# Two cross-attention layers with a tanh FFN and a quantised gated FFN

A Trainium2 kernel in raw Bass, and a series of changes to it. Each change is traced through the code, then its result is given.

The attention phase runs 96 units per batch element (16 heads for each of four tiles in layer 0, then 8 heads for each in layer 1) as a software pipeline: in slot s PE, ACT and DVE handle unit s and lagged units, then, like Pool, the side jobs that `schedule` put in `AT[s]`. PE computes scores, transposes probabilities and multiplies by the values; DVE takes the row maximum and the low half, ACT the exponential and the high half, and Pool does updates and the low parts of splits. Side jobs normalise a tile, split it into parts in `parts["q"]` or `parts["k"]`, and transpose four head groups through two shared PSUM banks, a emptied by ACT and d by DVE one slot later. Engines are ordered by counting semaphores, whose targets come from unit numbers, tile numbers or a job's position in `JOBS`. Later phases compute the quantised gate, up and down products.

## The inputs

The reference program's inputs, by name, type and shape:

~~~text
x: float32 [8, 512, 512]
ctx_2048: float32 [8, 512, 1024]
itok_Bx1_68_817: int32 [8, 1]
mask_BxS2_ik0: int32 [8, 512]
g_xattn: float32 [2]
g_ffn: float32 [2]
L0_xattn_b: float32 [512]
L0_ffn_weight: float32 [512, 512]
L0_ffn_aux_weight1: float32 [512, 512]
L0_ffn_aux_weight2: float32 [512, 512]
L0_ffn_bias: float32 [512]
L1_xattn_b: float32 [1]
L1_ffn_w_gate: float32 [1536, 512]
L1_ffn_w_up: float32 [1536, 512]
L1_ffn_w_down: float32 [512, 1536]
~~~

## The kernel

This version passes the check below. Parts that the changes do not touch are left out, as marked.

~~~python
from contextlib import ExitStack
import concourse.bass as bass
import numpy as np
from concourse import mybir
F32 = mybir.dt.float32
F32R = mybir.dt.float32r
BF16 = mybir.dt.bfloat16
F16 = mybir.dt.float16
I32 = mybir.dt.int32
I16 = mybir.dt.int16
U16 = mybir.dt.uint16
ALU = mybir.AluOpType
ACT = mybir.ActivationFunctionType
AX = mybir.AxisListType
RMAX = bass.bass_isa.ReduceOp.max
P = 128
B, S, D = 8, 512, 512
T = S // P
C = D // P
H0, H1 = 16, 8
DH0, DH1 = D // H0, D // H1
G = H0 // 4
OFF = 8
EPS = 1e-5
MASK0, MASK1 = 1e12, 1e30
BIG = 3e38
SEGMENTS = [(layer, t) for layer in (0, 1) for t in range(T)]
UNITS = [(k, layer, t, h) for k, (layer, t) in enumerate(SEGMENTS) for h in range(H1 if layer else H0)]
NU = len(UNITS)
START = {seg: next(u for u, x in enumerate(UNITS) if x[0] == k) for k, seg in enumerate(SEGMENTS)}
END = {seg: START[seg] + (H1 if seg[0] else H0) for seg in SEGMENTS}
LAG_T, LAG_LO, LAG_PV = 2, 3, 4
ST = 3 * DH0
NORMS = ("q", "f", "y")
Q_SCALE = (-DH0 ** -0.5, -DH1 ** -0.5)
class Held:
    def __init__(self, sem):
        self.act, self.dve, self.pool, self.sp = (sem("held_" + e) for e in ("act", "dve", "pool", "sp"))
def bank_of(what):
    if what[0].endswith("_turn") and what[0] != "f_turn":
        return "ad"[what[2] % 2]
    if what[0] == "f_turn":
        return "a"
    return "d" if what[0] == "f_mm" and what[2] == 1 else None
def holds(what):
    return "d" if what[0] == "f_mm" else bank_of(what)
def schedule():
    at = {}
    def free_from(slot, bank):
        while any(holds(w) == bank for k in (-1, 0, 1) for w in at.get(slot + k, [])):
            slot += 1
        return slot
    def put(slot, *what):
        at.setdefault(slot, []).append(what)
    def norm(slot, j, t):
        put(slot, "norm", j, t)
        put(slot + 1, "norm2", j, t)
        put(slot + 2, "xn", j, t)
    def queries(slot, t, turn):
        norm(slot, "q", t)
        put(slot + 3, "q_split", t)
        for g in range(G):
            turn = free_from(turn, "ad"[g % 2])
            put(turn, "q_turn", t, g)
    for t in range(T):
        e = END[0, t] + LAG_PV
        put(e, "end0", t)
        norm(e + 2, "f", t)
        put(e + 5, "f_turn", t)
        put(e + 6, "f_mm", t, 0)
        put(e + 7, "f_mm", t, 1)
        put(e + 9, "f_out", t)
        e = END[1, t] + LAG_PV
        put(e, "end1", t)
        norm(e + 2, "y", t)
        put(e + 6, "y_out", t)
    for t, slot in enumerate((2, 13, 29, NU - 9)):
        queries(slot, (0, t), slot + 5)
    for t in range(T):
        slot = END[0, t] + LAG_PV + (11 if t else 17)
        queries(slot, (1, t), max(slot + 5, END[1, t - 2] - 1 if t >= 2 else 0))
    put(30, "bias")
    slot = 0
    for kc in range(T):
        slot = max(16 + 16 * kc, slot + 1)
        put(slot, "kv_split", kc)
        for g in range(G):
            slot = free_from(slot + (0 if g else 6), "ad"[g % 2])
            put(slot, "k_turn", kc, g)
    for slot, jobs in at.items():
        for w in jobs:
            if w[0] == "q_turn":
                layer, t = w[1]
                assert slot <= (START[1, t] if layer else START[0, t + 1] if t + 1 < T else NU) - 2, w
    for jobs in at.values():
        used = [holds(w) for w in jobs if holds(w)]
        assert len(used) == len(set(used)), jobs
    return at
AT = schedule()
JOBS = [w for s in sorted(AT) for w in AT[s]]
WRAP = max(AT) + 2 - NU
assert all(w[0] in ("end1", "y_out") or w[1] == "y" for s, jobs in AT.items() if s >= NU - 1 for w in jobs)
PROLOGUE = [("bias",)]
for _kc in range(T):
    PROLOGUE += [("kv_split", _kc)] + [("k_turn", _kc, g) for g in range(G)]
PROLOGUE += [("norm", "q", (0, T - 1)), ("norm2", "q", (0, T - 1)), ("xn", "q", (0, T - 1)), ("q_split", (0, T - 1))] + [("q_turn", (0, T - 1), g) for g in range(G)]
def number(want):
    return tuple({w: n for n, w in enumerate(w for w in jobs if want(w))} for jobs in (PROLOGUE, JOBS))
BANK_NO = {k: number(lambda w: bank_of(w) == k) for k in "ad"}
NORM_NO = {j: number(lambda w: w[:2] == ("norm", j)) for j in NORMS}
KV_NO = number(lambda w: w[0] == "kv_split")
BIAS_NO = number(lambda w: w[0] == "bias")
def emptying_at(slot):
    return [w for w in AT.get(slot - 1, []) if bank_of(w)]
def others_at(slot):
    return [w for w in AT.get(slot, []) if not bank_of(w)]
class Place:
    def __init__(self, pair=None, par=0):
        self.pair, self.par = pair, par
        self.bi = None if pair is None else 2 * pair + par
        self.next_par = 0 if pair is None else 1 - par
        self.next_b = 0 if pair is None else (2 * pair + 1 if par == 0 else (2 * pair + 2) % B)
    def count(self, numbers, what, each=1, more=0):
        pre, per = numbers
        if self.bi is None:
            return OFF + each * pre[what] + more
        return self.bi * (each * len(per)) + each * (len(pre) + per[what]) + more + OFF
    def unit(self, u):
        return self.bi * NU + (u + 1 + OFF)
    def nth(self, per, k):
        return self.bi * per + (k + OFF)
def run_slots(eng, slot):
    def batch(now, after):
        for s in range(WRAP, NU):
            slot(s, now, None)
        for s in range(WRAP):
            slot(s, after, now)
    for s in range(WRAP):
        slot(s, Place(0, 0), None)
    with eng.Fori(0, B // 2 - 1) as pair:
        batch(Place(pair, 0), Place(pair, 1))
        batch(Place(pair, 1), Place(pair + 1, 0))
    pair = B // 2 - 1
    batch(Place(pair, 0), Place(pair, 1))
    batch(Place(pair, 1), None)
def units_at(s, now, before, lag=0):
    place, u = (now, s - lag) if s >= lag else (before, s - lag + NU)
    return [(place, u)] if place else []
def steps_at(s, now, before, jobs_at=lambda s: AT.get(s, [])):
    return [(before, w) for w in jobs_at(s + NU) if before] + [(now, w) for w in jobs_at(s) if now]
def tile_of_q0(place, t):
    return (place.par, t + 1) if t + 1 < T else (place.next_par, 0)
def fold_weights(nc, sb, sem, dram, banks, ident, w_ffn):
    w_in = [sb(f"w_in{k}", [P, C, D], F32) for k in range(4)]
    w_leftT = sb("w_leftT", [P, C, P], F32)
    loaded = sem("w_loaded")
    turned = sem("w_turned")
    done = sem("w_done")
    moved = sem("w_moved")
    def pe_program(pe):
        pe.wait_ge(loaded, 16 * 4)
        for n in range(2 * C):
            left, right = (w_in[1], w_in[2]) if n < C else (w_in[0], w_in[3])
            if n:
                pe.wait_ge(moved, 2 * n - 1)
            for c in range(C):
                last = nc.tensor.transpose(banks[0][:, P * c:P * c + P], left[:, n % C, P * c:P * c + P], ident[:, :])
            last.then_inc(turned, 1)
            pe.wait_ge(moved, 2 * n + 1)
            for c in range(C):
                last = nc.tensor.matmul(banks[1][:, :], w_leftT[:, c, :], right[:, c, :], start=(c == 0), stop=(c == C - 1))
            last.then_inc(done, 1)
    def dve_program(dve):
        for n in range(2 * C):
            out = w_in[3] if n < C else w_ffn
            dve.wait_ge(turned, n + 1)
            if n:
                dve.wait_ge(done, n)
            nc.vector.tensor_copy(w_leftT[:, :, :].rearrange("p c i -> p (c i)"), banks[0][:, :]).then_inc(moved, 1)
            dve.wait_ge(done, n + 1)
            nc.vector.tensor_copy(out[:, n % C, :], banks[1][:, :]).then_inc(moved, 1)
    def sp_program(sp):
        sp.dma_start(ident[:, :], dram["ident"]).then_inc(loaded, 16)
        for k, name in ((1, "L0_ffn_aux_weight1"), (2, "L0_ffn_aux_weight2"), (0, "L0_ffn_weight")):
            sp.dma_start(w_in[k][:, :, :], dram[name].rearrange("(c p) d -> p c d", p=P)).then_inc(loaded, 16)
    def idle(_):
        pass
    return pe_program, idle, dve_program, idle, sp_program
def phase1(nc, sb, sem, held, dram, gates, banks, ident, w_ffn):
    iota = sb("iota", [P, S], F32)
    half = sb("half", [P, 1], F32)
    b0_row = sb("b0_row", [P, S], F32)
    b1_col = sb("b1_col", [P, 1], F32)
    ffn_bias = sb("ffn_bias", [P, D], F32)
    seq_i = sb("seq_i", [P, B], I32)
    seq_f = sb("seq_f", [P, B], F32)
    nbias = sb("nbias", [P, 2, 2, S], F32)
    x = sb("x", [P, 2, T, D], F32)
    kv = sb("kv", [P, 2, 2 * D], F32)
    kT = sb("kT", [P, 2, H0, S], F32R)
    v = sb("v", [P, 2, T, 3, D], BF16)
    v_rest = sb("v_rest", [P, D], F32)
    qT = [sb("q0T", [P, 2, H0, P], F32R), sb("q1T", [P, 2, H0, P], F32R)]
    parts = {j: sb("parts_" + j, [P, H0, 3, DH0], F32R) for j in ("q", "k")}
    xn = {j: sb("xn_" + j, [P, D], F32) for j in NORMS}
    stat = {j: sb("stat_" + j, [P, 6], F32) for j in NORMS}
    mv = {j: sb("mv_" + j, [P, 2], F32) for j in NORMS}
    rstd = {j: sb("rstd_" + j, [P, 4], F32) for j in NORMS}
    xnT = sb("xnT", [P, C, P], F32)
    f_out = sb("f_out", [P, D], F32)
    p = sb("p", [P, 2, S], F32)
    pT_hi = sb("pT_hi", [P, 4, S], F16)
    pT_lo = sb("pT_lo", [P, 3, S], F16)
    nmax = sb("nmax", [P, 4], F32)
    rsum = [sb("rsum0", [P, 2, H0], F32), sb("rsum1", [P, 2, H1], F32)]
    rinv = [sb("rinv0", [P, H0], F32), sb("rinv1", [P, H1], F32)]
    o_sb = [sb("o_sb0", [P, D], F32), sb("o_sb1", [P, D], F32)]
    ymax = sb("ymax", [P, T], F32)
    yall = dram["yall"]
# ... lines 220 to 248 left out
    def mask_row(par):
        return nbias[:, par, 1, :].bitcast(I32)
    N_CONSTS = 16 * 7
    def x_tile(place, j, t):
        if j == "q":
            layer, t = t
            par, t = (place.par, t) if layer else tile_of_q0(place, t)
        else:
            par = place.par
        return x[:, par, t, :]
    def emptied(what, place):
        if what[0] == "f_turn":
            return xnT[:, :, :].rearrange("p c i -> p (c i)"), misc["a"][:, :]
        kind, a, g = what
# ... lines 263 to 268 left out
    def wait_turned(eng, place, j, what):
        jobs = PROLOGUE if place.bi is None else JOBS
        turns = [w for w in jobs if w[0] == j + "_turn"]
        before = [w for w in turns if jobs.index(w) < jobs.index(what)]
        if not before and place.bi is None:
            return
        for k in "ad":
            w = [w for w in (before or turns) if bank_of(w) == k][-1]
            n = place.count(BANK_NO[k], w, 1, 1)
            eng.wait_ge(filled[k], n if before else n - len(BANK_NO[k][1]))
    def pe_job(pe, place, what):
        kind, k = what[0], bank_of(what)
        if kind in ("q_turn", "k_turn"):
            j, g = kind[0], what[2]
            if g == 0:
                no, w = (KV_NO, ("kv_split", what[1])) if j == "k" else (NORM_NO[j], ("norm", j, what[1]))
                pe.wait_ge(hi_part[j], place.count(no, w, 1, 1))
                pe.wait_ge(lo_part[j], place.count(no, w, 1, 1))
# ... lines 287 to 291 left out
            last.then_inc(filled[k], 1)
        elif kind == "f_turn":
            pe.wait_ge(normed["f"], place.count(NORM_NO["f"], ("norm", "f", what[1]), 1, 1))
            pe.wait_ge(freed["a"], place.count(BANK_NO["a"], what))
            for c in range(C):
                last = nc.tensor.transpose(misc["a"][:, P * c:P * c + P], xn["f"][:, P * c:P * c + P], ident[:, :])
            last.then_inc(filled["a"], 1)
        elif kind == "f_mm":
            if what[2] == 0:
                pe.wait_ge(freed["a"], place.count(BANK_NO["a"], ("f_turn", what[1]), 1, 1))
                pe.wait_ge(freed["d"], place.count(BANK_NO["d"], ("f_mm", what[1], 1)))
            for c in range(2 * what[2], 2 * what[2] + 2):
                last = nc.tensor.matmul(misc["d"][:, :], xnT[:, c, :], w_ffn[:, c, :], start=(c == 0), stop=(c == C - 1))
            if what[2] == 1:
                last.then_inc(filled["d"], 1)
    def pe_scores(pe, place, u):
        _, layer, t, h = UNITS[u]
        if h == 0:
            job = t if layer else t - 1
            for k, g in (("a", G - 2), ("d", G - 1)):
                if job >= 0:
                    pe.wait_ge(freed[k], place.count(BANK_NO[k], ("q_turn", (layer, job), g), 1, 1))
                else:
                    pe.wait_ge(freed[k], place.bi * len(BANK_NO[k][1]) + (len(BANK_NO[k][0]) + OFF))
# ... lines 316 to 318 left out
        stacks = [2 * h, 2 * h + 1] if layer else [h]
        for n, k in enumerate(stacks):
            last = nc.tensor.matmul(s_bank[u % 2][:, :], qT[layer][0:ST, t % 2, k, :],
                                    kT[0:ST, place.par, k, :], start=(n == 0), stop=(n == len(stacks) - 1))
        last.then_inc(s_ready, 1)
    def pe_turn(pe, place, u):
        pe.wait_ge(exp_done, place.unit(u))
        pe.wait_ge(lo_done, place.unit(u - 2))
        for c in range(T):
            last = nc.tensor.transpose(pT_bank[u % 2][:, P * c:P * c + P], p[:, u % 2, P * c:P * c + P], ident[:, :])
        last.then_inc(pT_ready, 1)
    def pe_values(pe, place, u):
# ... lines 331 to 336 left out
        terms = [(c, part, n) for c in range(T) for part, n in ((0, 0), (0, 1), (0, 2), (1, 0), (1, 1))]
        for i, (c, part, n) in enumerate(terms):
            pT = pT_lo[:, u % 3, :] if part else pT_hi[:, u % 4, :]
            last = nc.tensor.matmul(o_bank[k % 2][:, dh * h:dh * h + dh], pT[:, P * c:P * c + P],
                                    v[:, place.par, c, n, dh * h:dh * h + dh], start=(i == 0), stop=(i == len(terms) - 1))
        last.then_inc(pv_done, 1)
    def pe_program(pe):
# ... lines 344 to 348 left out
        def slot(s, now, before):
            for place, u in units_at(s, now, before):
                pe_scores(pe, place, u)
            for place, u in units_at(s, now, before, LAG_PV):
                pe_values(pe, place, u)
            for place, u in units_at(s, now, before, LAG_T):
                pe_turn(pe, place, u)
            for place, what in steps_at(s, now, before):
                pe_job(pe, place, what)
        run_slots(pe, slot)
    def act_job(act, place, what):
        kind = what[0]
        if kind == "q_split":
            act.wait_ge(normed["q"], place.count(NORM_NO["q"], ("norm", "q", what[1]), 1, 1))
            wait_turned(act, place, "q", what)
            split_high("q", xn["q"][:, :])
        elif kind == "xn":
            j, t = what[1:]
            n, what = NORM_NO[j], ("norm", j, t)
            if j in parts:
                act.wait_ge(lo_part[j], place.count(n, what))
            elif j == "f":
                act.wait_ge(filled["a"], place.count(BANK_NO["a"], ("f_turn", (t - 1) % T), 1, 1 - (len(BANK_NO["a"][1]) if t == 0 else 0)))
            else:
                act.wait_ge(y_max, place.count(n, what))
                act.wait_ge(y_store, place.bi * (16 * T) + 16 * (t + 1))
            act.wait_ge(rs_step[j], place.count(n, what, 4, 4))
            nc.scalar.activation(xn[j][:, :], x_tile(place, j, t), ACT.Identity, bias=rstd[j][:, 3:4],
                                 scale=rstd[j][:, 2:3]).then_inc(normed[j], 1)
        elif kind == "kv_split":
            kc = what[1]
            act.wait_ge(kv_in[kc % 2], kv_loaded(place, kc))
            wait_turned(act, place, "k", what)
            split_high("k", kv[:, kc % 2, 0:D])
        elif bank_of(what) == "a":
            act.wait_ge(filled["a"], place.count(BANK_NO["a"], what, 1, 1))
            if kind == "f_turn":
                act.wait_ge(filled["d"], place.count(BANK_NO["d"], ("f_mm", what[1], 1)))
            out, bank = emptied(what, place)
            nc.scalar.activation(out, bank, ACT.Copy).then_inc(freed["a"], 1)
        elif kind == "f_out":
            act.wait_ge(freed["d"], place.count(BANK_NO["d"], ("f_mm", what[1], 1), 1, 1))
            nc.scalar.activation(f_out[:, :], f_out[:, :], ACT.Tanh).then_inc(f_tanh, 1)
    def high_and_low(j):
        if j == "k":
            return parts[j][:, :, 0:2, :], parts[j][:, :, 2, :]
        return parts[j][:, :, 0:3:2, :], parts[j][:, :, 1, :]
    def split_high(j, src):
        src = src.rearrange("p (h d) -> p h d", h=H0).unsqueeze(2).broadcast_to([P, H0, 2, DH0])
        nc.scalar.activation(high_and_low(j)[0], src, ACT.Copy).then_inc(hi_part[j], 1)
    def kv_loaded(place, kc):
        n = kc // 2 + 1
        return 16 * n if place.bi is None else place.bi * 32 + 16 * (2 + n)
    def act_exp(act, place, u):
        _, layer, t, h = UNITS[u]
        act.wait_ge(max_ready, place.unit(u))
        act.wait_ge(pT_ready, place.unit(u - 2))
        if h == 0:
            act.wait_ge(end_step[layer], place.nth(3 * T, 3 * t - 3))
        nc.scalar.activation(p[:, u % 2, :], s_bank[u % 2][:, :], ACT.Exp, bias=nmax[:, u % 4:u % 4 + 1], scale=-1.0,
                             accum_out=rsum[layer][:, t % 2, h:h + 1]).then_inc(exp_done, 1)
    def act_hi(act, place, u):
        act.wait_ge(pT_ready, place.unit(u))
        act.wait_ge(pv_done, place.unit(u - 4))
        nc.scalar.activation(pT_hi[:, u % 4, :], pT_bank[u % 2][:, :], ACT.Copy).then_inc(hi_done, 1)
    def act_program(act):
# ... lines 415 to 420 left out
        def slot(s, now, before):
            for place, u in units_at(s, now, before):
                act_exp(act, place, u)
            for place, u in units_at(s, now, before, LAG_T):
                act_hi(act, place, u)
            for place, what in steps_at(s, now, before, emptying_at):
# ... lines 427 to 430 left out
    def dve_max(dve, place, u):
        _, layer, t, h = UNITS[u]
        dve.wait_ge(s_ready, place.unit(u))
        dve.wait_ge(exp_done, place.unit(u - 4))
        dve.sem_inc(held.dve, 1)
        out = s_bank[u % 2][:, :]
        nc.vector.tensor_tensor_reduce(out, out, nbias[:, place.par, layer, :], 1.0, BIG, ALU.add, ALU.min,
                                       nmax[:, u % 4:u % 4 + 1]).then_inc(max_ready, 1)
    def dve_lo(dve, place, u):
        dve.wait_ge(hi_done, place.unit(u))
        dve.wait_ge(pv_done, place.unit(u - 3))
        nc.vector.tensor_tensor(pT_lo[:, u % 3, :], pT_bank[u % 2][:, :], pT_hi[:, u % 4, :],
                                ALU.subtract).then_inc(lo_done, 1)
    def dve_job(dve, place, what):
        kind = what[0]
        if kind == "norm":
            j, t = what[1:]
            if j == "q" and t == (0, T - 1):
# ... lines 449 to 461 left out
        elif kind == "norm2":
            j, t = what[1:]
            dve.wait_ge(stats[j], place.count(NORM_NO[j], ("norm", j, t), 2, 1))
            dve.sem_inc(held.dve, 1)
            nc.vector.bn_aggr(mv[j][:, :], stat[j][:, :]).then_inc(stats[j], 1)
        elif bank_of(what) == "d" and kind != "f_mm":
            dve.wait_ge(filled["d"], place.count(BANK_NO["d"], what, 1, 1))
            out, bank = emptied(what, place)
            nc.vector.tensor_copy(out, bank).then_inc(freed["d"], 1)
        elif kind in ("end0", "end1"):
            layer, t = int(kind[3]), what[1]
            dh, heads = (DH1, H1) if layer else (DH0, H0)
            k, u = SEGMENTS.index((layer, t)), END[layer, t] - 1
            dve.wait_ge(exp_done, place.unit(u))
            nc.vector.reciprocal(rinv[layer][:, :], rsum[layer][:, t % 2, :]).then_inc(end_step[layer], 1)
# ... lines 477 to 482 left out
            nc.vector.tensor_tensor(o_sb[layer][:, :].rearrange("p (h d) -> p h d", h=heads),
                                    o_bank[k % 2][:, :].rearrange("p (h d) -> p h d", h=heads),
                                    rinv[layer][:, :].unsqueeze(2).broadcast_to([P, heads, dh]),
                                    ALU.mult).then_inc(end_step[layer], 1)
        elif kind == "f_mm" and what[2] == 1:
            dve.wait_ge(filled["d"], place.count(BANK_NO["d"], what, 1, 1))
            dve.wait_ge(f_step, place.nth(2 * T, 2 * what[1]))
            nc.vector.tensor_tensor(f_out[:, :], misc["d"][:, :], ffn_bias[:, :], ALU.add).then_inc(freed["d"], 1)
        elif kind == "y_out":
            t = what[1]
            dve.wait_ge(normed["y"], place.count(NORM_NO["y"], ("norm", "y", t), 1, 1))
            nc.vector.tensor_reduce(yall[:, bass.ds(place.bi * T + t, 1)], xn["y"][:, :], AX.X, ALU.max,
                                    apply_absolute_value=True).then_inc(y_max, 1)
        elif kind == "bias":
# ... lines 497 to 506 left out
    def dve_program(dve):
# ... lines 508 to 518 left out
        def slot(s, now, before):
            for place, u in units_at(s, now, before):
                dve_max(dve, place, u)
            for place, u in units_at(s, now, before, LAG_LO):
                dve_lo(dve, place, u)
            for place, what in steps_at(s, now, before, emptying_at):
# ... lines 525 to 528 left out
    def split_low(pool, place, j, numbers, what, src):
        pool.wait_ge(hi_part[j], place.count(numbers, what, 1, 1))
        high, low = high_and_low(j)
        nc.gpsimd.tensor_tensor(low, src.rearrange("p (h d) -> p h d", h=H0), high[:, :, 0, :].bitcast(F32),
                                ALU.subtract).then_inc(lo_part[j], 1)
    def pool_job(pool, place, what):
        kind = what[0]
        if kind == "norm2":
            j, t = what[1:]
            n, what = NORM_NO[j], ("norm", j, t)
            pool.wait_ge(stats[j], place.count(n, what, 2, 2))
            pool.wait_ge(normed[j], place.count(n, what))
# ... lines 541 to 550 left out
            nc.gpsimd.tensor_scalar(rstd[j][:, 3:4], mv[j][:, 0:1], rstd[j][:, 2:3], -1.0, ALU.mult,
                                    ALU.mult).then_inc(rs_step[j], 1)
        elif kind == "q_split":
            split_low(pool, place, "q", NORM_NO["q"], ("norm", "q", what[1]), xn["q"][:, :])
        elif kind == "kv_split":
            kc = what[1]
            pool.wait_ge(kv_in[kc % 2], kv_loaded(place, kc))
            split_low(pool, place, "k", KV_NO, what, kv[:, kc % 2, 0:D])
            vals, out = kv[:, kc % 2, D:2 * D], v[:, place.next_par, kc]
            if place.bi is not None:
                pool.wait_ge(pv_done, place.unit(-1))
# ... lines 562 to 571 left out
        elif kind in ("end0", "end1"):
# ... lines 573 to 575 left out
            nc.gpsimd.tensor_tensor(xt, xt, o_sb[layer][:, :], ALU.add).then_inc(x_step[layer], 1)
        elif kind == "f_out":
            t = what[1]
            xt = x[:, place.par, t, :]
            pool.wait_ge(f_tanh, place.nth(T, t + 1))
            pool.sem_inc(held.pool, 1)
            nc.gpsimd.tensor_scalar(f_out[:, :], f_out[:, :], gates[:, 2:3], 1.0, ALU.mult, ALU.mult).then_inc(f_step, 1)
            pool.wait_ge(f_step, place.nth(2 * T, 2 * t + 1))
            nc.gpsimd.tensor_tensor(xt, xt, f_out[:, :], ALU.add).then_inc(f_step, 1)
    def pool_program(pool):
        for s in (*rs_step.values(), *lo_part.values(), v_step, *x_step, f_step):
# ... lines 587 to 591 left out
        def slot(s, now, before):
            for place, what in steps_at(s, now, before):
                pool_job(pool, place, what)
        run_slots(pool, slot)
    def rows(ap, b):
        return ap[b].rearrange("(t p) d -> p t d", p=P)
    def spread(ap, n):
        return ap.partition_broadcast(P)
    def sp_program(sp):
# ... lines 601 to 610 left out
        sp.dma_start(mask_row(0), dram["mask_BxS2_ik0"][0].partition_broadcast(P)).then_inc(mask_in, 16)
        for kc in range(T):
            load_kv(sp, Place(), kc)
        with sp.Fori(0, B // 2) as pair:
            for par in (0, 1):
# ... lines 616 to 621 left out
                for what in JOBS:
                    if what[0] == "kv_split":
                        load_kv(sp, place, what[1])
                    elif what[0] == "y_out":
                        t = what[1]
                        sp.wait_ge(x_step[1], place.nth(T, t + 1))
                        sp.dma_start(dram["x_mid"][place.bi * T + t], x[:, par, t, :]).then_inc(x_store, 16)
                        sp.wait_ge(normed["y"], place.count(NORM_NO["y"], ("norm", "y", t), 1, 1))
                        sp.dma_start(dram["y_mid"][place.bi * T + t], xn["y"][:, :]).then_inc(y_store, 16)
        sp.wait_ge(x_store, 16 * (B * T + 1))
        sp.wait_ge(y_store, 16 * (B * T + 1))
    def load_kv(sp, place, kc):
        if place.bi is not None or kc >= 2:
            what = ("kv_split", kc)
            sp.wait_ge(hi_part["k"], place.count(KV_NO, what, 1, -1))
            sp.sem_inc(held.sp, 1)
            sp.wait_ge(v_step, place.count(KV_NO, what, 4, -4))
        sp.dma_start(kv[:, kc % 2, :], dram["ctx_2048"][place.next_b, P * kc:P * kc + P, :]).then_inc(kv_in[kc % 2], 16)
    return pe_program, act_program, dve_program, pool_program, sp_program
I = 1536
N_BLK = B * S // 512
IT = I // P
PAIRS = IT // 2
GROUPS = IT // 4
QMAX = 32767.0
WMAX = 7.0
WBLK = 32
SIG = 65536.0
ROUND = 1.5 * 2 ** 23
TINY = 1e-12
SCALARS = ("x_scale", "x_inv", "gate_scale", "gate_c", "g2_unit", "g2_scale", "g2_c", "up_scale", "up_c",
           "o_unit", "o_scale", "o_c", "out_factor")
class Turns:
# ... lines 655 to 668 left out
    def load(self, sp, n, k, source):
        sp.wait_ge(self.restored, n - 1 + OFF)
        sp.dma_start(self.raw[:, k, :], source).then_inc(self.loaded[k], 16)
    def quantise_x(self, dve, n, half_n, k, x_inv):
        dve.wait_ge(self.loaded[k], 16 * half_n + 16)
        self.nc.vector.tensor_scalar(self.raw[:, k, :], self.raw[:, k, :], x_inv[:, 0:1], ROUND,
                                     ALU.mult, ALU.add).then_inc(self.quantised, 1)
    def quantise_w(self, dve, n, half_n, n4, k):
        size, scale, inv = self.size[:, k, :], self.scale[:, k, :], self.inv[:, k, :]
        dve.wait_ge(self.loaded[k], 16 * half_n + 16)
        self.nc.vector.tensor_reduce(size, self.raw[:, k, :].rearrange("p (b w) -> p b w", w=WBLK), AX.X, ALU.max,
                                     apply_absolute_value=True).then_inc(self.w_step, 1)
        dve.wait_ge(self.restored, n - 1 + OFF)
        dve.wait_ge(self.w_step, n4 + 1 + OFF)
        self.nc.vector.tensor_scalar(scale, size, 1.0 / WMAX, TINY, ALU.mult, ALU.max).then_inc(self.w_step, 1)
        dve.wait_ge(self.w_step, n4 + 2 + OFF)
        self.nc.vector.reciprocal(inv, scale).then_inc(self.w_step, 1)
# ... lines 686 to 692 left out
    def restore_x(self, pool, n, k):
        pool.wait_ge(self.quantised, n + 1 + OFF)
        pool.wait_ge(self.turned, n - 1 + OFF)
        pool.sem_inc(self.held.pool, 1)
        self.nc.gpsimd.tensor_scalar(self.src[:, k, :], self.raw[:, k, :], -ROUND, 1.0, ALU.add,
                                     ALU.mult).then_inc(self.restored, 1)
    def restore_w(self, pool, n, k):
        pool.wait_ge(self.quantised, n + 1 + OFF)
        pool.wait_ge(self.turned, n - 1 + OFF)
        self.nc.gpsimd.tensor_tensor(self.src[:, k, :].rearrange("p (b w) -> p b w", w=WBLK),
                                     self.raw[:, k, :].rearrange("p (b w) -> p b w", w=WBLK),
                                     self.scale[:, k, :].unsqueeze(2).broadcast_to([P, D // WBLK, WBLK]),
                                     ALU.mult).then_inc(self.restored, 1)
    def transpose(self, pe, n, k):
        pe.wait_ge(self.restored, n + 1 + OFF)
        pe.wait_ge(self.low, n - 1 + OFF)
        for c in range(4):
            last = self.nc.tensor.transpose(self.banks[k][:, P * c:P * c + P], self.src[:, k, P * c:P * c + P],
                                            self.ident[:, :])
        last.then_inc(self.turned, 1)
    def put_high(self, act, n, k, out):
        act.wait_ge(self.turned, n + 1 + OFF)
        act.sem_inc(self.held.act, 1)
        self.nc.scalar.activation(out, self.banks[k][:, :].rearrange("p (c i) -> p c i", i=P),
                                  ACT.Copy).then_inc(self.high, 1)
    def put_low(self, dve, n, k, out, high):
        dve.wait_ge(self.high, n + 1 + OFF)
        self.nc.vector.tensor_tensor(out, self.banks[k][:, :].rearrange("p (c i) -> p c i", i=P),
                                     high.bitcast(F32), ALU.subtract).then_inc(self.low, 1)
    def start(self, engines):
        for eng, s in (("dve", self.quantised), ("dve", self.w_step), ("dve", self.low), ("pool", self.restored),
                       ("pe", self.turned), ("act", self.high)):
            if eng in engines:
                engines[eng].sem_inc(s, OFF)
class Scales:
    def __init__(self, nc, sem, name):
        self.nc, self.step, self.n = nc, sem(name), 0
    def then(self, dve, inst):
        inst.then_inc(self.step, 1)
        self.n += 1
        dve.wait_ge(self.step, self.n)
    def mult(self, dve, out, a, b):
        self.then(dve, self.nc.vector.tensor_scalar(out[:, 0:1], a[:, 0:1], b if isinstance(b, float) else b[:, 0:1],
                                                    None, ALU.mult))
    def scale(self, dve, scale, size, unit, c):
        self.mult(dve, c, size, unit)
        self.then(dve, self.nc.vector.tensor_scalar(scale[:, 0:1], c[:, 0:1], 1.0 / QMAX, TINY, ALU.mult, ALU.max))
        self.then(dve, self.nc.vector.reciprocal(c[:, 0:1], scale[:, 0:1]))
        self.mult(dve, c, c, unit)
def quantised_products(nc, sb, sem, held, dram, banks, ident, sc, w_hl, name, acc_name, gate_q, weights, gates):
# ... lines 743 to 762 left out
    def w_dst(m, part, i):
        return weights[m][1][:, part, :, bass.ds(i * P, P)]
    def x_dst(par, part, j):
        return x_hl[:, par, part, :, P * j:P * j + P]
    def x_items(blk, next_par):
        return [(j + 1, n_weights + 4 * blk + 4 + j, 2 * blk + (n_weights + 4 + j) // 2, j % 2, j) for j in range(4)]
    def each_block(eng, body):
        with eng.Fori(0, N_BLK // 2) as two:
            for par in (0, 1):
                body(2 * two + par, par)
    def first_x():
        return [(n_weights + j, (n_weights + j) // 2, j % 2, j) for j in range(4)]
    def sp_program(sp):
        for m, (w, _) in enumerate(weights):
            with sp.Fori(0, 3) as r:
                for k in range(4):
# ... lines 779 to 781 left out
        def block(blk, par):
            items = {s: rest for s, *rest in x_items(blk, 1 - par)}
            for s in range(PAIRS):
                u = blk * PAIRS + s
                if s in items:
                    n, _, k, j = items[s]
                    turns.load(sp, n, k, dram["y_mid"][((blk + 1) % N_BLK) * 4 + j])
                if up:
# ... lines 790 to 798 left out
    def pe_program(pe):
# ... lines 800 to 808 left out
        def block(blk, par):
            items = {s: rest for s, *rest in x_items(blk, 1 - par)}
            pe.wait_ge(turns.high, n_weights + 4 * blk + 4 + OFF)
            pe.wait_ge(turns.low, n_weights + 4 * blk + 4 + OFF)
            for s in range(PAIRS):
# ... lines 814 to 816 left out
                for half in (0, 1):
                    i = 2 * s + half
                    terms = [(a, b, c) for a, b in ((0, 0), (0, 1), (1, 0)) for c in range(C)]
                    for t, (a, b, c) in enumerate(terms):
                        last = nc.tensor.matmul(acc[s % 3][half][:, :], w_hl[:, a, c, P * i:P * i + P],
                                                x_hl[:, par, b, c, :], start=(t == 0), stop=(t == len(terms) - 1))
                last.then_inc(acc_ready, 1)
                if s in items:
                    n, _, k, j = items[s]
                    turns.transpose(pe, n, k)
        each_block(pe, block)
    def act_program(act):
# ... lines 829 to 839 left out
        def block(blk, par):
            items = {s: rest for s, *rest in x_items(blk, 1 - par)}
            for s in range(PAIRS):
                u = blk * PAIRS + s
                if s in items:
                    n, _, k, j = items[s]
                    act.wait_ge(acc_ready, 6 * blk + OFF)
                    turns.put_high(act, n, k, x_dst(1 - par, 0, j))
# ... lines 848 to 861 left out
    def dve_program(dve):
# ... lines 863 to 867 left out
        else:
            nc.vector.tensor_reduce(tops[:, 0:1], dram["yall"][:, :], AX.X, ALU.max).then_inc(col_top, 1)
            dve.wait_ge(top, 1)
            scales.scale(dve, sc["x_scale"], tops[:, 1:2], 1.0, sc["x_inv"])
# ... lines 872 to 882 left out
        def block(blk, par):
            items = {s: rest for s, *rest in x_items(blk, 1 - par)}
            for s in range(PAIRS):
                u = blk * PAIRS + s
                if s in items:
                    n, half_n, k, j = items[s]
                    turns.quantise_x(dve, n, half_n, k, sc["x_inv"])
                dve.wait_ge(acc_out, u + 1 + OFF)
                nc.vector.tensor_reduce(cols[:, bass.ds(u, 1)], out[:, s % 2, :, :].rearrange("p a i -> p (a i)"), AX.X,
                                        ALU.max, apply_absolute_value=True).then_inc(acc_max, 1)
                if s in items:
                    turns.put_low(dve, n, k, x_dst(1 - par, 1, j), x_dst(1 - par, 0, j))
                if up:
# ... lines 896 to 899 left out
                    dve.wait_ge(g2_done, u + 1 + OFF)
                    nc.vector.tensor_reduce(cols2[:, bass.ds(u, 1)], work[:, s % 2, :], AX.X, ALU.max,
                                            apply_absolute_value=True).then_inc(g2_max, 1)
        each_block(dve, block)
        dve.wait_ge(acc_max, N_BLK * PAIRS + OFF)
        nc.vector.tensor_reduce(tops[:, 2:3], cols[:, :], AX.X, ALU.max).then_inc(col_top, 1)
        dve.wait_ge(top, 1 if up else 2)
        if not up:
            scales.scale(dve, sc["gate_scale"], tops[:, 3:4], sc["x_scale"], sc["gate_c"])
        else:
            scales.scale(dve, sc["up_scale"], tops[:, 3:4], sc["x_scale"], sc["up_c"])
            scales.mult(dve, sc["g2_unit"], sc["gate_scale"], 1.0 / SIG)
            dve.wait_ge(g2_max, N_BLK * PAIRS + OFF)
            nc.vector.tensor_reduce(tops[:, 0:1], cols2[:, :], AX.X, ALU.max).then_inc(col_top, 1)
            dve.wait_ge(top, 2)
            scales.scale(dve, sc["g2_scale"], tops[:, 1:2], sc["g2_unit"], sc["g2_c"])
            scales.mult(dve, sc["o_unit"], sc["g2_scale"], sc["up_scale"])
    def pool_program(pool):
# ... lines 918 to 929 left out
        def block(blk, par):
            items = {s: rest for s, *rest in x_items(blk, 1 - par)}
            for s in range(PAIRS):
                u = blk * PAIRS + s
                if s in items:
                    n, _, k, j = items[s]
                    turns.restore_x(pool, n, k)
                if up:
# ... lines 938 to 952 left out
N_GRP = N_BLK * GROUPS
def product_sizes(nc, sb, sem, held, dram, banks, ident, sc, w_hl, gate_q, gates):
# ... lines 955 to 970 left out
    def gq(n):
        return g_all[:, bass.ds(n * 2048, 2048)]
    def w_dst(part, g, r):
        return w_hl[:, part, bass.ds(4 * g, 4), P * r:P * r + P]
    def each_group(eng, body):
        with eng.Fori(0, N_GRP // 2) as two:
            for par in (0, 1):
                body(2 * two + par, par, two)
# ... lines 979 to 984 left out
        def load(n, slot):
            sp.dma_start(up_f[:, slot, :].rearrange("p (u i) -> p u i", u=2),
                         dram["up"][bass.ds(2 * n, 2)].rearrange("u p i -> p u i")).then_inc(up_in[slot], 16)
        def group(n, par, two):
            sp.wait_ge(o_max, n + OFF)
            load((n + 1) % N_GRP, 1 - par)
            sp.wait_ge(up_quantised, n + 1 + OFF)
            sp.dma_start(dram["up_q"][n], up_q[:, par, :]).then_inc(stored[par], 16)
# ... lines 993 to 997 left out
    def pe_program(pe):
        turns.start({"pe": pe})
        with pe.Fori(0, GROUPS) as g:
            for r in range(4):
                turns.transpose(pe, 4 * g + r, r % 2)
# ... lines 1003 to 1021 left out
    def dve_program(dve):
# ... lines 1023 to 1032 left out
        def group(n, par, two):
# ... lines 1034 to 1038 left out
            dve.wait_ge(o_done, n + 1 + OFF)
            nc.vector.tensor_reduce(cols[:, bass.ds(n, 1)], up_f[:, par, :], AX.X, ALU.max,
                                    apply_absolute_value=True).then_inc(o_max, 1)
        each_group(dve, group)
        dve.wait_ge(o_max, N_GRP + OFF)
        nc.vector.tensor_reduce(tops[:, 0:1], cols[:, :], AX.X, ALU.max).then_inc(col_top, 1)
        dve.wait_ge(top, 1)
        scales.scale(dve, sc["o_scale"], tops[:, 1:2], sc["o_unit"], sc["o_c"])
# ... lines 1047 to 1065 left out
def down_product(nc, sb, sem, held, dram, banks, sc, w_hl, gate_q):
# ... lines 1067 to 1083 left out
    SLOTS = 2 * GROUPS
    def two_blocks(eng, body):
        with eng.Fori(0, N_BLK // 2) as two:
            for k in range(SLOTS):
                body(SLOTS * two + k, k, two)
# ... lines 1089 to 1091 left out
        def load_x(t, j):
            sp.dma_start(x_mid[:, j, :], dram["x_mid"][t]).then_inc(x_in[j], 16)
        def turn_over(first):
            for j in range(4):
                sp.wait_ge(added, first + j + 1 + OFF)
                sp.dma_start(out[first + j], res[:, j % 2, :]).then_inc(stored[j % 2], 16)
                load_x((first + 4 + j) % (4 * N_BLK), j)
# ... lines 1099 to 1135 left out
        def group(n, k, two):
            act.wait_ge(prod_done, n + 1 + OFF)
            nc.scalar.activation(up_q[:, k % 2, :], prod[:, :], ACT.Copy, scale=sc["o_c"][:, 0:1]).then_inc(o_quantised, 1)
            act.wait_ge(o_quantised, n + 1 + OFF)
            act.wait_ge(o_used, n - 1 + OFF)
            nc.scalar.activation(o_hl[:, k % 2, 0, :], up_q[:, k % 2, :], ACT.Copy).then_inc(high, 1)
# ... lines 1142 to 1170 left out
        def add(first, two, b):
            for j in range(4):
                pool.wait_ge(acc_out, first + j + 1 + OFF)
                pool.wait_ge(x_in[j], 32 * two + (16 * b + 16))
                nc.gpsimd.tensor_tensor(res[:, j % 2, :], res[:, j % 2, :], x_mid[:, j, :], ALU.add).then_inc(added, 1)
# ... lines 1176 to 1182 left out
        def _(sp):
            sp_program(sp)
        @block.scalar
        def _(act):
            act_program(act)
        @block.tensor
        def _(pe):
            pe_program(pe)
        @block.vector
        def _(dve):
            dve_program(dve)
        @block.gpsimd
        def _(pool):
            pool_program(pool)
def build(nc, dram):
    with ExitStack() as ctx:
        def sem(name):
            return ctx.enter_context(nc.semaphore(name))
        def buffers(stage):
            return lambda name, shape, dt: stage.enter_context(nc.sbuf_tensor(name, shape, dt))
# ... lines 1203 to 1208 left out
        banks = [ctx.enter_context(nc.psum_tensor(f"bank{k}", [P, 512], F32)) for k in range(8)]
        phase = ctx.enter_context(ExitStack())
        w_ffn = phase.enter_context(nc.sbuf_tensor("w_ffn", [P, C, D], F32))
# ... lines 1212 to 1232 left out
INPUTS = ("x", "ctx_2048", "itok_Bx1_68_817", "mask_BxS2_ik0", "g_xattn", "g_ffn", "L0_xattn_b", "L0_ffn_weight",
          "L0_ffn_aux_weight1", "L0_ffn_aux_weight2", "L0_ffn_bias", "L1_xattn_b", "L1_ffn_w_gate", "L1_ffn_w_up",
          "L1_ffn_w_down")
def kernel(**inputs):
# ... lines 1237 to 1242 left out
    dram = {name: nc.dram_tensor("in_" + name, a.shape, mybir.dt.from_np(a.dtype), kind="ExternalInput").ap()
            for name, a in arrays.items()}
    dram["out"] = nc.dram_tensor("out", (B, S, D), F32, kind="ExternalOutput").ap()
    for name, shape, dt in SCRATCH:
        dram[name] = nc.dram_tensor(name, shape, dt, kind="Internal").ap()
    build(nc, dram)
    return run_bass_kernel_spmd(nc, [{"in_" + name: a for name, a in arrays.items()}], core_ids=[0]).results[0]["out"]
SCRATCH = (("x_mid", (B * T, P, D), F32), ("y_mid", (B * T, P, D), F32), ("gate", (N_BLK * PAIRS, P, 1024), F32),
           ("up", (N_BLK * PAIRS, P, 1024), F32), ("up_q", (N_GRP, P, 2048), I16))
~~~

## The check

Each version is built for the chip and then run in the instruction-level simulator with its race detector on. The run must end, and the outputs must be finite and agree with the reference within bounds. A version can fail by a data race (a PSUM bank conflict among them), a semaphore race, a deadlock, NaN or inf, wrong values, a read of memory that it has not written, or a refusal by the build. The simulator fills memory that was never written with NaN and refuses most reads of bytes that still belong to an earlier tile.

## Change 1, to the kernel above

~~~diff
--- before.py
+++ after.py
@@ -55,13 +55,12 @@
     def norm(slot, j, t):
         put(slot, "norm", j, t)
         put(slot + 1, "norm2", j, t)
-        put(slot + 2, "xn", j, t)
+        put(slot + 3, "xn", j, t)
     def queries(slot, t, turn):
         norm(slot, "q", t)
-        put(slot + 3, "q_split", t)
+        put(slot + 4, "q_split", t)
         for g in range(G):
-            turn = free_from(turn, "ad"[g % 2])
-            put(turn, "q_turn", t, g)
+            put(free_from(turn, "ad"[g % 2]), "q_turn", t, g)
     for t in range(T):
         e = END[0, t] + LAG_PV
         put(e, "end0", t)
~~~

The change puts `xn` and `q_split` one slot later and searches each `q_turn` slot from the same `turn` instead of from the previous group's slot. Two things are to be checked: whether no `q_turn` runs on PE before the `g == 0` one that waits on `hi_part` and `lo_part`, and whether `f_turn`, now sharing a slot with its `xn`, still reads `xn["f"]` only after `normed["f"]`.

For query tile (1, 0) `turn` is 42. `f_turn` holds bank a at 41 and the `f_mm` jobs hold d at 42 and 43, so the four searches give 43, 45, 45, 47. For (1, 2) they start at 71 and give 71, 71, 75, 77. Every other tile gets `turn`, `turn`, `turn` + 2, `turn` + 2. Equal slots keep the order of `put`, so `g == 0` comes first on PE in every tile, and its waits on `hi_part` and `lo_part` hold the turns behind it. The splits, at 6, 17, 33, 41, 51, 67, 83 and 91, each follow the previous tile's last turn, so `wait_turned` covers it.

`xn` and `f_turn` of the FFN meet in slots 25, 41, 57 and 73, on ACT and PE. PE waits for `normed["f"]` to reach 4 * bi + t + 1 + 8, which tile t's own activation supplies. Ahead of `xn`, ACT needs from PE the scores of unit s and the transpose of unit s - 2, and `slot` issues both before `pe_job`. The read is ordered and the wait can be met.

Verdict: it passes the check.

Result: the version passed the check.

## Change 2, on top of change 1

~~~diff
--- before.py
+++ after.py
@@ -60,37 +60,32 @@
         norm(slot, "q", t)
         put(slot + 4, "q_split", t)
         for g in range(G):
-            put(free_from(turn, "ad"[g % 2]), "q_turn", t, g)
+            turn = free_from(turn, "ad"[g % 2])
+            put(turn, "q_turn", t, g)
     for t in range(T):
         e = END[0, t] + LAG_PV
         put(e, "end0", t)
         norm(e + 2, "f", t)
-        put(e + 5, "f_turn", t)
-        put(e + 6, "f_mm", t, 0)
-        put(e + 7, "f_mm", t, 1)
-        put(e + 9, "f_out", t)
+        put(e + 6, "f_turn", t)
+        put(e + 8, "f_mm", t, 0)
+        put(e + 9, "f_mm", t, 1)
+        put(e + 11, "f_out", t)
         e = END[1, t] + LAG_PV
         put(e, "end1", t)
         norm(e + 2, "y", t)
         put(e + 6, "y_out", t)
-    for t, slot in enumerate((2, 13, 29, NU - 9)):
-        queries(slot, (0, t), slot + 5)
+    for t, slot in enumerate((2, 12, 28, NU - 10)):
+        queries(slot, (0, t), slot + 6)
     for t in range(T):
-        slot = END[0, t] + LAG_PV + (11 if t else 17)
-        queries(slot, (1, t), max(slot + 5, END[1, t - 2] - 1 if t >= 2 else 0))
+        slot = END[0, t] + LAG_PV + (13 if t else 17)
+        queries(slot, (1, t), max(slot + 6, END[1, t - 2] + 1 if t >= 2 else 0))
     put(30, "bias")
-    slot = 0
     for kc in range(T):
-        slot = max(16 + 16 * kc, slot + 1)
+        slot = 16 + 16 * kc
         put(slot, "kv_split", kc)
         for g in range(G):
             slot = free_from(slot + (0 if g else 6), "ad"[g % 2])
             put(slot, "k_turn", kc, g)
-    for slot, jobs in at.items():
-        for w in jobs:
-            if w[0] == "q_turn":
-                layer, t = w[1]
-                assert slot <= (START[1, t] if layer else START[0, t + 1] if t + 1 < T else NU) - 2, w
     for jobs in at.values():
         used = [holds(w) for w in jobs if holds(w)]
         assert len(used) == len(set(used)), jobs
~~~

The change re-times the FFN and query jobs, restores the running `turn`, starts each `kv_split` at `16 + 16 * kc`, and drops the `q_turn` deadline assert. Two things are to be checked: whether each tile's last `q_turn` precedes, in PE order, the `pe_scores` that waits on its `freed` count, and whether every `k_turn` of one chunk precedes the next `kv_split` in `JOBS`.

In a tile's first unit `pe_scores` waits for `freed` of groups 2 and 3. The last turns of (0, 0), (0, 1), (0, 2), (1, 0) and (1, 1) lie at 10, 20, 36, 49 and 63, before units 16, 32, 48, 64 and 72. For (1, 2) `turn` is 73; `f_turn` at 74 and `f_mm` at 76 and 77 push the groups to 76, 79, 79 and 81. Unit 80 would then wait in slot 80 for a bank that PE fills in slot 81: a deadlock, but one that an earlier slot of the same batch forestalls.

Chunk 2 has its `kv_split` at 48. Bank a is held at 55, 58 and 60, bank d at 60, 61 and 63, so its `k_turn` jobs land at 62, 65, 65 and 67. The `kv_split` of chunk 3 stands at 64, among them. Its `wait_turned` sees only earlier turns: chunk 2's group 0 on a, and chunk 1's group 3, slot 40, on d.

ACT may therefore overwrite `parts["k"]` before PE reads group 1 in slot 65. That turn has no `hi_part` wait, which stands under `if g == 0:`. The write and the read race.

Verdict: it fails with a data race.

Result: the version failed with a data race.

~~~text
RaceCondition: Single-core race (core 0)
READ(parts_k) without proper synchronization with prior op WRITE(parts_k) which is Activation instruction #183, but this READ is only synchronized with Activation instructions through #178.
Prior Instruction I-1230 : ACT Activation wait:S[d_filled]>=R[Activation_tmp_966] out=[dt.float32r@parts_k_set:[[1536, 128], [96, 16], [1, 64]]] in=[dt.float32@kv_set+1024:[[2048, 128], [32, 16], [0, 2], [1, 32]], 0, 1, 0] func=ActivationFunctionType.Copy  update:S[hi_part_k]++1
Current Instruction I-6611 :  PE Matmult wait:S[d_freed]>=R[PE_tmp_6501] out=[dt.float32@bank7_set:[[512, 96], [1, 128]]] in=[dt.float32@ident_set:[[128, 128], [1, 128]], dt.float32@parts_k_set+384:[[1536, 128], [1, 96]]] start_tensor_calc=True stop_tensor_calc=True is_transpose=True tile_size=(128, 128) tile_position=(0, 0) 
~~~

## Change 3, to the kernel above

~~~diff
--- before.py
+++ after.py
@@ -29,7 +29,7 @@
 NU = len(UNITS)
 START = {seg: next(u for u, x in enumerate(UNITS) if x[0] == k) for k, seg in enumerate(SEGMENTS)}
 END = {seg: START[seg] + (H1 if seg[0] else H0) for seg in SEGMENTS}
-LAG_T, LAG_LO, LAG_PV = 2, 3, 4
+LAG_T, LAG_LO, LAG_PV = 2, 3, 5
 ST = 3 * DH0
 NORMS = ("q", "f", "y")
 Q_SCALE = (-DH0 ** -0.5, -DH1 ** -0.5)
@@ -60,13 +60,13 @@
         norm(slot, "q", t)
         put(slot + 3, "q_split", t)
         for g in range(G):
-            turn = free_from(turn, "ad"[g % 2])
+            turn = turn + (g == 2) if t == (1, T - 1) else free_from(turn, "ad"[g % 2])
             put(turn, "q_turn", t, g)
     for t in range(T):
         e = END[0, t] + LAG_PV
         put(e, "end0", t)
-        norm(e + 2, "f", t)
-        put(e + 5, "f_turn", t)
+        norm(e + 1, "f", t)
+        put(e + 4, "f_turn", t)
         put(e + 6, "f_mm", t, 0)
         put(e + 7, "f_mm", t, 1)
         put(e + 9, "f_out", t)
~~~

The change raises `LAG_PV` to 5, moves the `f` norm and `f_turn` one slot nearer `end0`, and places the last layer-1 `q_turn` jobs without `free_from`. Two things are to be checked: whether back-to-back `q_turn` jobs on one bank are separated by `freed` waits that can be met, and whether `pT_hi` and `pT_lo` slots are rewritten only after the later `pe_values` has read them.

For tile (1, 3) `turn` starts at max(85, 79) = 85, and `turn + (g == 2)` gives 85, 85, 86, 86 on banks a, d, a, d, within the assert's limit of 86. Before `g == 2` can reuse bank a, ACT must empty `g == 0`, in its slot 86. Ahead of that ACT runs `act_exp` for unit 86 and `act_hi` for 84, which need the scores of 86 and the transpose of 84; PE issues both in slot 86 before `pe_job`. DVE empties `g == 1` in slot 86 after `dve_max` for 86 and `dve_lo` for 83, whose inputs come from those scores, ACT's slot 85 and `pv_done` of unit 80 in PE's slot 85. Groups 2 and 3 are emptied in slot 87, ahead of unit 88. No circle closes.

`pe_values` for u now runs in PE's slot u + 5. The same `pT_hi` slot is rewritten by `act_hi` for u + 4, in ACT's slot u + 6, after `pv_done` reaches `place.unit(u)`. The same `pT_lo` slot is rewritten by `dve_lo` for u + 3, in DVE's slot u + 6, after the same count. The last matmul of u gives that count, so both halves have been read.

Verdict: it passes the check.

Result: the version passed the check.

## Change 4, on top of change 1

~~~diff
--- before.py
+++ after.py
@@ -65,32 +65,26 @@
         e = END[0, t] + LAG_PV
         put(e, "end0", t)
         norm(e + 2, "f", t)
-        put(e + 5, "f_turn", t)
-        put(e + 6, "f_mm", t, 0)
-        put(e + 7, "f_mm", t, 1)
-        put(e + 9, "f_out", t)
+        put(e + 6, "f_turn", t)
+        put(e + 8, "f_mm", t, 0)
+        put(e + 9, "f_mm", t, 1)
+        put(e + 11, "f_out", t)
         e = END[1, t] + LAG_PV
         put(e, "end1", t)
         norm(e + 2, "y", t)
         put(e + 6, "y_out", t)
-    for t, slot in enumerate((2, 13, 29, NU - 9)):
-        queries(slot, (0, t), slot + 5)
+    for t, slot in enumerate((2, 12, 28, NU - 10)):
+        queries(slot, (0, t), slot + 6)
     for t in range(T):
-        slot = END[0, t] + LAG_PV + (11 if t else 17)
-        queries(slot, (1, t), max(slot + 5, END[1, t - 2] - 1 if t >= 2 else 0))
+        slot = END[0, t] + LAG_PV + (13 if t else 17)
+        queries(slot, (1, t), max(slot + 6, END[1, t - 2] + 1 if t >= 2 else 0))
     put(30, "bias")
-    slot = 0
     for kc in range(T):
-        slot = max(16 + 16 * kc, slot + 1)
+        slot = 16 + 16 * kc
         put(slot, "kv_split", kc)
         for g in range(G):
-            slot = free_from(slot + (0 if g else 6), "ad"[g % 2])
+            slot = free_from(slot + (2 if g else 6), "ad"[g % 2])
             put(slot, "k_turn", kc, g)
-    for slot, jobs in at.items():
-        for w in jobs:
-            if w[0] == "q_turn":
-                layer, t = w[1]
-                assert slot <= (START[1, t] if layer else START[0, t + 1] if t + 1 < T else NU) - 2, w
     for jobs in at.values():
         used = [holds(w) for w in jobs if holds(w)]
         assert len(used) == len(set(used)), jobs
~~~

The change re-times the FFN and query jobs, spaces `k_turn` searches two slots apart, starts each `kv_split` at `16 + 16 * kc`, and drops the `q_turn` deadline assert. Two things are to be checked: whether every `k_turn` of one chunk precedes the next `kv_split` in `JOBS`, and whether each tile's last `q_turn` precedes, in PE order, the `pe_scores` waiting on its `freed` count.

Chunk 1 has its `kv_split` at 32, and its searches start at 38, 40, 42 and 50. Bank a is held at 42 by `f_turn` and at 44 and 46 by `q_turn`, so group 2 lands at 48; bank d is held at 49, so group 3 lands at 51. The `kv_split` of chunk 2 stands at 48, ahead of group 3 in `JOBS`. Its `wait_turned` takes chunk 1's group 2 on a and group 1, slot 40, on d, so group 3 is not covered.

Once `hi_part` rises, Pool's `split_low` writes chunk 2 into `parts["k"]`. PE reads group 3 of chunk 1 in slot 51, and PE waits for `lo_part` only under `if g == 0:`, which for chunk 2 comes at 62. No line orders Pool's write against that read: a data race.

Of the last `q_turn` jobs, tile (1, 3) has `turn` = 87 and places groups 2 and 3 at 89, after `pe_scores` for unit 88. Tile (1, 2) has group 3 at 79, emptied in DVE's slot 80 behind `dve_max` for 80. Both would deadlock, but slot 51 is reached first in the same batch.

Verdict: it fails with a data race.

Result: the version failed with a data race.

~~~text
RaceCondition: Single-core race (core 0)
READ(parts_k) without proper synchronization with prior op WRITE(parts_k) which is Pool instruction #75, but this READ is only synchronized with Pool instructions through #74.
Prior Instruction I-22383 :  PL TensorTensor wait:S[hi_part_k]>=R[Pool_tmp_22380] out=[dt.float32r@parts_k_set+64:[[1536, 128], [96, 16], [1, 32]]] in=[dt.float32@kv_set:[[2048, 128], [1, 512]], dt.float32@parts_k_set:[[1536, 128], [96, 16], [1, 32]]] op=AluOpType.subtract  update:S[lo_part_k]++1
Current Instruction I-6110 :  PE Matmult wait:S[d_freed]>=R[PE_tmp_6004] out=[dt.float32@bank7_set:[[512, 96], [1, 128]]] in=[dt.float32@ident_set:[[128, 128], [1, 128]], dt.float32@parts_k_set+1152:[[1536, 128], [1, 96]]] start_tensor_calc=True stop_tensor_calc=True is_transpose=True tile_size=(128, 128) tile_position=(0, 0) 
~~~

## Change 5, on top of change 1

~~~diff
--- before.py
+++ after.py
@@ -65,10 +65,10 @@
         e = END[0, t] + LAG_PV
         put(e, "end0", t)
         norm(e + 2, "f", t)
-        put(e + 5, "f_turn", t)
-        put(e + 6, "f_mm", t, 0)
-        put(e + 7, "f_mm", t, 1)
-        put(e + 9, "f_out", t)
+        put(e + 6, "f_turn", t)
+        put(e + 8, "f_mm", t, 0)
+        put(e + 9, "f_mm", t, 1)
+        put(e + 11, "f_out", t)
         e = END[1, t] + LAG_PV
         put(e, "end1", t)
         norm(e + 2, "y", t)
~~~

The change moves `f_turn` one slot later and both `f_mm` jobs and `f_out` two slots later, leaving the arguments of `queries` as they were. Two things are to be checked: whether the layer-1 `norm` that now shares a slot with `f_out` reads `x` only after the final `f_step` add, and whether each tile's `g == 0` `q_turn`, which alone waits on `hi_part` and `lo_part`, still comes first on PE.

`f_out` of tile 1 moves to slot 47, where `norm` of query tile (1, 1) also stands. Pool's last write to `x` there is `nc.gpsimd.tensor_tensor(xt, xt, f_out[:, :], ALU.add).then_inc(f_step, 1)`. `f_step` is counted by tile, with `place.nth(2 * T, ...)`, so a shared slot changes no count. ACT's tanh needs bank d emptied, which DVE does in slot 46, so no circle closes either.

For query tile (1, 0) every group searches from `turn` = 42. `f_turn` of tile 1 now holds bank a at 42, so `g == 0` goes to 44. `f_mm` holds bank d at 44 and 45, so `g == 1` finds 42 free and runs first on PE.

`q_split` stands at 41, and the waits on `hi_part` and `lo_part` are under `if g == 0:`. Ahead of `g == 1` in slot 42, `f_turn` waits for `normed["f"]`, whose `xn` precedes `q_split` in `AT[41]`, and `pe_turn` waits for `exp_done` of unit 40. Neither covers ACT's write of `parts["q"]` or Pool's, so group 1's transpose races with the split.

Verdict: it fails with a data race.

Result: the version failed with a data race.

~~~text
RaceCondition: Single-core race (core 0)
READ(parts_q) without proper synchronization with prior op WRITE(parts_q) which is Activation instruction #123, but this READ is only synchronized with Activation instructions through #122.
Prior Instruction I-980 : ACT Activation wait:S[d_filled]>=R[Activation_tmp_921] out=[dt.float32r@parts_q_set:[[1536, 128], [96, 16], [64, 2], [1, 32]]] in=[dt.float32@xn_q_set:[[512, 128], [32, 16], [0, 2], [1, 32]], 0, 1, 0] func=ActivationFunctionType.Copy  update:S[hi_part_q]++1
Current Instruction I-5800 :  PE Matmult wait:S[d_freed]>=R[PE_tmp_5792] out=[dt.float32@bank7_set:[[512, 96], [1, 128]]] in=[dt.float32@ident_set:[[128, 128], [1, 128]], dt.float32@parts_q_set+384:[[1536, 128], [1, 96]]] start_tensor_calc=True stop_tensor_calc=True is_transpose=True tile_size=(128, 128) tile_position=(0, 0) 
~~~
